# A change to a kernel

A Trainium2 kernel in Tile for eight cores. Each change is traced through the code before it is run; then its result is given, and at the end why.

## The inputs

From the reference program:

~~~python
kernel_name = 'mk_flamingo_gated_d1_seqx_r4_aeed24'
~~~

The reference program's inputs, by name, type and shape, before any split over the cores:

~~~text
x: bfloat16 [16, 256, 256]
ctx_1024: bfloat16 [16, 256, 256]
g_xattn: bfloat16 [1]
g_ffn: bfloat16 [1]
L0_xattn_w_q: bfloat16 [256, 256]
L0_xattn_b_q: bfloat16 [256]
L0_xattn_w_k: bfloat16 [256, 256]
L0_xattn_b_k: bfloat16 [256]
L0_xattn_w_v: bfloat16 [256, 256]
L0_xattn_b_v: bfloat16 [256]
L0_xattn_w_o: bfloat16 [256, 256]
L0_xattn_b_o: bfloat16 [256]
L0_ffn_conf_w: bfloat16 [8, 256]
L0_ffn_conf_b: bfloat16 [8]
L0_ffn_gate_w: bfloat16 [8, 1024, 256]
L0_ffn_up_w: bfloat16 [8, 1024, 256]
L0_ffn_down_w: bfloat16 [8, 256, 1024]
L0_ffn_wealth: bfloat16 [8]
~~~

## The kernel

This version passes the check below. Parts that the changes do not touch are left out, as marked.

~~~python
import concourse.bass as bass
import concourse.tile as tile
from concourse import dve_ops, mybir
BF = mybir.dt.bfloat16
F16 = mybir.dt.float16
F32 = mybir.dt.float32
I32 = mybir.dt.int32
U32 = mybir.dt.uint32
ALU = mybir.AluOpType
ACTF = mybir.ActivationFunctionType
AX = mybir.AxisListType
PSUM = bass.MemoryType.PSUM
ENGS = [mybir.EngineType.PE, mybir.EngineType.Activation, mybir.EngineType.DVE]
GROUPS = [list(range(8))]
ALL8 = ("core_a", "core_b", "hbm")
def input_shard_spec():
    return {
        "x": (ALL8, None, None),
        "ctx_1024": (ALL8, None, None),
        "L0_ffn_gate_w": (None, ALL8, None),
        "L0_ffn_up_w": (None, ALL8, None),
        "L0_ffn_down_w": (None, None, ALL8),
    }
def kernel(tc, ins, outs):
    nc = tc.nc
    from contextlib import ExitStack
    with ExitStack() as es:
        sb = es.enter_context(tc.tile_pool(name="sb", bufs=1))
        es.enter_context(tc.manual_schedule(engines=set(ENGS) | {mybir.EngineType.Pool}))
        es1 = es.enter_context(ExitStack())
        p1 = es1.enter_context(tc.tile_pool(name="p1", bufs=1))
        wk = es1.enter_context(tc.tile_pool(name="wk", bufs=2))
        def row(ap):
            return ap.rearrange("(o n) -> o n", o=1)
        x_sb = sb.tile([128, 4, 256], BF, name="x_sb")
        ctx_sb = p1.tile([128, 4, 256], BF, name="ctx_sb")
        wnat = {n: p1.tile([128, 2, 256], BF, name=f"wnat_{n}") for n in "qkvo"}
        gate_sb = p1.tile([128, 8, 256], BF, name="gate_sb")
        up_sb = p1.tile([128, 8, 256], BF, name="up_sb")
        down_sb = p1.tile([128, 8, 2, 128], BF, name="down_sb")
        def load_w(eng, n):
            eng.dma_start(out=wnat[n][:], in_=ins[f"L0_xattn_w_{n}"][:].rearrange("(o p) d -> p o d", p=128))
# ... lines 43 to 46 left out
        misc = sb.tile([1, 32], BF, name="misc")
        nc.vector.memset(misc[:], 0.0)
        conf_sb = sb.tile([8, 256], BF, name="conf_sb")
        brow = {}
        for n in ("q", "k"):
            brow[n] = sb.tile([1, 16, 32], BF, name=f"brow_{n}")
# ... lines 53 to 56 left out
        table = sb.tile([1, 2], F32, name="table")
# ... lines 58 to 65 left out
        bocol = sb.tile([128, 2], BF, name="bocol")
        nc.sync.dma_start(out=bocol[:], in_=ins["L0_xattn_b_o"][:].rearrange("(c p) -> p c", p=128))
        brow["o"] = sb.tile([1, 1, 256], BF, name="brow_o")
        nc.sync.dma_start(out=brow["o"][:, 0, :], in_=row(ins["L0_xattn_b_o"][:]))
        ball = p1.tile([128, 1, 256], BF, name="ball")
        nc.sync.dma_start(out=ball[:, 0, :], in_=row(ins["L0_xattn_b_v"][:]).to_broadcast([128, 256]))
        load_w(nc.sync, "o")
        nc.scalar.dma_start(out=gate_sb[:], in_=ins["L0_ffn_gate_w"][:].rearrange("e p d -> p e d"))
        nc.sync.dma_start(out=up_sb[:], in_=ins["L0_ffn_up_w"][:].rearrange("e p d -> p e d"))
        nc.sync.dma_start(out=down_sb[:], in_=ins["L0_ffn_down_w"][:].rearrange("e (o p) i -> p e o i", p=128))
        identf = sb.tile([128, 128], F32, name="identf")
        ident = sb.tile([128, 128], BF, name="ident")
        nc.gpsimd.memset(identf[:], 0.0)
        nc.gpsimd.affine_select(out=identf[:], in_=identf[:], compare_op=ALU.not_equal, fill=1.0, base=0, pattern=[[-1, 128]], channel_multiplier=1)
        ones = sb.tile([1, 128], BF, name="ones")
        nc.vector.memset(ones[:], 1.0)
        onesf = sb.tile([1, 128], F32, name="onesf")
        nc.vector.memset(onesf[:], 1.0)
        mhalf = sb.tile([128, 2], F32, name="mhalf")
        nc.vector.memset(mhalf[:], -0.5)
        wT = {}
        for n in ("q", "k"):
            wT[n] = p1.tile([128, 2, 16, 32], BF, name=f"wT_{n}")
            nc.vector.memset(wT[n][:], 0.0)
        va, mpad = [], []
        for b in range(2):
            va.append(p1.tile([128, 2, 16, 17], BF, name=f"va{b}"))
            nc.gpsimd.memset(va[b][:, :, :, 16:17], 1.0)
            mpad.append(p1.tile([128, 2, 16, 32], BF, name=f"mpad{b}"))
            nc.vector.memset(mpad[b][:], 0.0)
        nc.vector.tensor_copy(out=ident[:], in_=identf[:])
        iota8 = sb.tile([128, 2, 2, 8], F32, name="iota8")
        nc.gpsimd.iota(iota8[:], pattern=[[0, 2], [0, 2], [1, 8]], base=0, channel_multiplier=0, allow_small_or_imprecise_dtypes=True)
        pre = sb.tile([128, 4, 16], F32, name="pre")
        nc.gpsimd.memset(pre[:], 0.0)
        slots = sb.tile([128, 1024], F16, name="slots")
        nc.gpsimd.iota(slots[:], pattern=[[1, 1024]], base=1, channel_multiplier=0, allow_small_or_imprecise_dtypes=True)
        onesb = sb.tile([128, 128], BF, name="onesb")
        nc.gpsimd.memset(onesb[:], 1.0)
        tri = sb.tile([128, 128], BF, name="tri")
        nc.gpsimd.affine_select(out=tri[:], in_=onesb[:], compare_op=ALU.is_gt, fill=0.0, base=0, pattern=[[1, 128]], channel_multiplier=-1)
        all_w = [sb.tile([128, 8, 1536], BF, name=f"all_w{k}") for k in range(4)]
        with tc.tile_pool(name="ps1", bufs=1, space=PSUM) as ps:
            def pE(shape=(128, 512), dt=F32):
                return ps.tile(list(shape), dt, name="pE", tag="E", bufs=3)
            def pM():
                return ps.tile([128, 2, 256], F32, name="pM", tag="M", bufs=3)
            def pX(shape, dt=F32):
                return ps.tile(list(shape), dt, name="pX", tag="X", bufs=1)
            def ln_stats(src):
                st = wk.tile([128, 2, 6], F32, name="ln_st", tag="ln_st")
                mv = wk.tile([128, 2, 2], F32, name="ln_mv", tag="ln_mv")
                rs = wk.tile([128, 2], F32, name="ln_rs", tag="ln_rs")
                for i in range(2):
                    nc.vector.bn_stats(out=st[:, i, :], in_=src[:, i, :])
                for i in range(2):
                    nc.vector.bn_aggr(out=mv[:, i, :], in_=st[:, i, :])
                nc.vector.tensor_scalar(rs[:], mv[:, :, 1], 1e-5, None, ALU.add)
                nc.gpsimd.tensor_tensor(out=rs[:], in0=rs[:], in1=mhalf[:], op=ALU.pow)
                return mv, rs
            def turn_tokens(dst, src, b):
                pt = pE((128, 2, 256), BF)
                for qt in range(2):
                    for ib in range(2):
                        nc.tensor.transpose(pt[:, ib, qt * 128:(qt + 1) * 128], src[:, 2 * b + qt, ib * 128:(ib + 1) * 128], ident[:])
                nc.scalar.copy(out=dst[:, :, b * 256:(b + 1) * 256], in_=pt[:])
            def turn_w(n, pt):
                for ib in range(2):
                    for ob in range(2):
                        nc.tensor.transpose(pt[:, ib, ob * 128:(ob + 1) * 128], wnat[n][:, ob, ib * 128:(ib + 1) * 128], ident[:])
                if n in ("q", "k"):
                    nc.vector.tensor_copy(out=wT[n][:, :, :, 0:16], in_=pt[:].rearrange("p i (h d) -> p i h d", d=16))
                else:
                    wT[n] = p1.tile([128, 2, 256], BF, name=f"wT_{n}")
                    nc.scalar.copy(out=wT[n][:], in_=pt[:])
            xn = p1.tile([128, 4, 256], BF, name="xn")
            xT = p1.tile([128, 2, 512], BF, name="xT")
            xnT = p1.tile([128, 2, 512], BF, name="xnT")
            ctxT = p1.tile([128, 2, 512], BF, name="ctxT")
            qp = p1.tile([128, 4, 512], BF, name="qp")
            kp = p1.tile([128, 4, 512], BF, name="kp")
# ... lines 147 to 151 left out
            for b in range(2):
                mv, rs = stats[b]
                for i in range(2):
                    nc.vector.tensor_scalar(xn[:, 2 * b + i, :], x_sb[:, 2 * b + i, :], mv[:, i, 0:1], rs[:, i:i + 1], ALU.subtract, ALU.mult)
            turn_w("k", pE((128, 2, 256), BF))
            turn_w("q", pE((128, 2, 256), BF))
            pcol = pX((128, 8))
            for i, n in enumerate(("q", "k")):
                for g in range(4):
                    nc.tensor.matmul(pcol[:, i * 4 + g:i * 4 + g + 1], lhsT=brow[n][:, g * 4:(g + 1) * 4, :].rearrange("p h d -> p (h d)"), rhs=ones[:, 0:1], start=True, stop=True)
            bcol = sb.tile([128, 8], F32, name="bcol")
            nc.vector.tensor_scalar(bcol[:, 0:4], pcol[:, 0:4], 0.25, None, ALU.mult)
            nc.vector.tensor_copy(out=bcol[:, 4:8], in_=pcol[:, 4:8])
            for b in range(2):
                turn_tokens(xnT, xn, b)
            def proj(n, g, src):
                pe = pE()
                for ib in range(2):
                    nc.tensor.matmul(pe[:], lhsT=wT[n][:, ib, g * 4:(g + 1) * 4, :].rearrange("p h d -> p (h d)"), rhs=src[:, ib, :], start=(ib == 0), stop=(ib == 1))
                if n == "q":
                    nc.scalar.activation(out=qp[:, g, :], in_=pe[:], func=ACTF.Identity, bias=bcol[:, g:g + 1], scale=0.25)
                else:
                    nc.vector.tensor_scalar(kp[:, g, :], pe[:], bcol[:, 4 + g:5 + g], None, ALU.add)
            def proj_v(b):
                pv = pE((128, 2, 256))
                for kt in range(2):
                    for ib in range(2):
                        nc.tensor.matmul(pv[:, kt, :], lhsT=ctxT[:, ib, b * 256 + kt * 128:b * 256 + (kt + 1) * 128], rhs=wT["v"][:, ib, :], start=(ib == 0), stop=(ib == 1))
                nc.vector.tensor_tensor(out=va[b][:, :, :, 0:16], in0=pv[:].rearrange("p t (h d) -> p t h d", d=16),
                                        in1=ball[:].to_broadcast([128, 2, 256]).rearrange("p t (h d) -> p t h d", d=16), op=ALU.add)
            my_w = [p1.tile([128, 1536], BF, name=f"my_w{k}") for k in range(4)]
            def turn_expert(e, copy):
                pt = pE((128, 768), BF)
                for ib in range(2):
                    nc.tensor.transpose(pt[:, ib * 128:(ib + 1) * 128], gate_sb[:, e, ib * 128:(ib + 1) * 128], ident[:])
                for ib in range(2):
                    nc.tensor.transpose(pt[:, 256 + ib * 128:256 + (ib + 1) * 128], up_sb[:, e, ib * 128:(ib + 1) * 128], ident[:])
                for ib in range(2):
                    nc.tensor.transpose(pt[:, 512 + ib * 128:512 + (ib + 1) * 128], down_sb[:, e, ib, :], ident[:])
                copy(out=my_w[e // 2][:, (e % 2) * 768:(e % 2 + 1) * 768], in_=pt[:])
            mpads, pms, qas, pxs, pas, atts = {}, {}, {}, {}, {}, {}
            def at(i):
                return i // 4, i % 4, slice((i // 4) * 256, (i // 4 + 1) * 256)
            def scores(i, jp):
                b, g, bq = at(i)
                for j in (2 * jp, 2 * jp + 1):
                    pms[i, j] = pM()
                for qt in range(2):
                    for j in (2 * jp, 2 * jp + 1):
                        r = slice(32 * j, 32 * j + 32)
                        nc.tensor.matmul(pms[i, j][:, qt, :], lhsT=qp[r, g, b * 256 + qt * 128:b * 256 + (qt + 1) * 128], rhs=kp[r, g, bq], start=True, stop=True)
            def rowmax(i, j):
                b, g, bq = at(i)
                nc.vector.tensor_reduce(out=mpad[b][:, :, g * 4 + j, 16:17].rearrange("p t o -> p (t o)"), in_=pms.pop((i, j))[:], axis=AX.X, op=ALU.max, negate=True)
            def turn_max(i):
                b, g, bq = at(i)
                mt = pX((128, 256), BF)
                for qt in range(2):
                    nc.tensor.transpose(mt[:, qt * 128:(qt + 1) * 128], mpad[b][:, qt, g * 4:(g + 1) * 4, :].rearrange("p h d -> p (h d)"), ident[:])
                qas[i] = mt
            def shift_q(i):
                b, g, bq = at(i)
                mt = qas[i]
                qas[i] = wk.tile([128, 256], BF, name="qa", tag="qa")
                nc.vector.tensor_tensor(out=qas[i][:], in0=mt[:], in1=qp[:, g, bq], op=ALU.add)
            def exps(i, jp):
                b, g, bq = at(i)
                pes = {j: pE((128, 2, 256)) for j in (2 * jp, 2 * jp + 1)}
                for kb in range(2):
                    for j in pes:
                        r = slice(32 * j, 32 * j + 32)
                        nc.tensor.matmul(pes[j][:, kb, :], lhsT=kp[r, g, b * 256 + kb * 128:b * 256 + (kb + 1) * 128], rhs=qas[i][r, :], start=True, stop=True)
                for j in pes:
                    pxs[i, j] = wk.tile([128, 2, 256], BF, name="pexp", tag="pexp", bufs=8)
                    nc.scalar.activation(out=pxs[i, j][:], in_=pes[j][:], func=ACTF.Exp)
            def weighted(i):
                b, g, bq = at(i)
                if g % 2 == 0:
                    pas[i // 2] = ps.tile([128, 2, 2, 4, 17], F32, name="pa", tag="P", bufs=1)
                pa = pas[i // 2]
                for j in range(4):
                    px = pxs.pop((i, j))
                    for qt in range(2):
                        for kb in range(2):
                            nc.tensor.matmul(pa[:, g % 2, qt, j, :], lhsT=px[:, kb, qt * 128:(qt + 1) * 128], rhs=va[b][:, kb, g * 4 + j, :], start=(kb == 0), stop=(kb == 1))
            def normalise(i):
                b, g, bq = at(i)
                pa = pas[i // 2]
                if g == 1:
                    atts[b] = p1.tile([128, 2, 256], BF, name=f"att{b}")
                rc = wk.tile([128, 2, 2, 4, 1], F32, name="rc", tag="rc")
                nc.vector.reciprocal(out=rc[:], in_=pa[:, :, :, :, 16:17])
                for qt in range(2):
                    nc.vector.tensor_tensor(
                        out=atts[b][:, qt, (g - 1) * 64:(g + 1) * 64].rearrange("p (a h d) -> p a h d", a=2, d=16),
                        in0=pa[:, :, qt, :, 0:16], in1=rc[:, :, qt].to_broadcast([128, 2, 4, 16]), op=ALU.mult)
            cst = {}
            def split3(src, n):
                parts = sb.tile([128, 3, 2, 8], BF, name=f"{n}_parts")
                rest = sb.tile([128, 2, 8], F32, name=f"{n}_rest")
                nc.gpsimd.tensor_copy(out=parts[:, 0], in_=src)
                nc.gpsimd.tensor_tensor(out=rest[:], in0=src, in1=parts[:, 0], op=ALU.subtract)
                nc.gpsimd.tensor_copy(out=parts[:, 1], in_=rest[:])
                nc.gpsimd.tensor_tensor(out=parts[:, 2], in0=rest[:], in1=parts[:, 1], op=ALU.subtract)
                return parts
            def prep0():
                miscf = sb.tile([1, 32], F32, name="miscf")
                nc.scalar.copy(out=miscf[:], in_=misc[:])
                conf_f = sb.tile([8, 256], F32, name="conf_f")
                nm = sb.tile([8, 1], F32, name="nm")
                nc.scalar.activation(out=conf_f[:], in_=conf_sb[:], func=ACTF.Copy, accum_out=nm[:])
                nc.gpsimd.tensor_scalar(nm[:], nm[:], 1.0 / 256.0, None, ALU.mult)
                nc.gpsimd.tensor_scalar(conf_f[:], conf_f[:], nm[:], None, ALU.subtract)
                cst.update(miscf=miscf, conf_f=conf_f)
            def prep1():
                pm = pX((128, 32))
                nc.tensor.matmul(pm[:], lhsT=onesf[:], rhs=cst["miscf"][:], start=True, stop=True)
                tg = sb.tile([128, 2], F32, name="tg")
                nc.scalar.activation(out=tg[:], in_=pm[:, 0:2], func=ACTF.Tanh)
                cbw = sb.tile([128, 2, 8], F32, name="cbw")
                nc.scalar.copy(out=cbw[:, 0, :], in_=pm[:, 8:16])
                nc.scalar.activation(out=cbw[:, 1, :], in_=pm[:, 16:24], func=ACTF.Copy, scale=0.5)
                cst.update(tg=tg, cbw=cbw)
            def prep2():
                pc = pX((128, 2, 8))
                for ib in range(2):
                    nc.tensor.transpose(pc[:, ib, :], cst["conf_f"][:, ib * 128:(ib + 1) * 128], identf[0:8, 0:8])
                confT = sb.tile([128, 2, 8], F32, name="confT")
                nc.scalar.copy(out=confT[:], in_=pc[:])
                cst.update(confp=split3(confT[:], "conf"))
            def prep3():
                pw = pX((128, 7, 8))
                for db in range(2):
                    for i, (ob, n) in enumerate((ob, n) for ob in range(2) for n in range(3)):
                        nc.tensor.matmul(pw[:, db, :], lhsT=wnat["o"][:, ob, db * 128:(db + 1) * 128], rhs=cst["confp"][:, n, ob, :], start=(i == 0), stop=(i == 5))
                for t in range(4):
                    for i, (ib, n) in enumerate((ib, n) for ib in range(2) for n in range(3)):
                        nc.tensor.matmul(pw[:, 2 + t, :], lhsT=xT[:, ib, t * 128:(t + 1) * 128], rhs=cst["confp"][:, n, ib, :], start=(i == 0), stop=(i == 5))
                for i, (ib, n) in enumerate((ib, n) for ib in range(2) for n in range(3)):
                    nc.tensor.matmul(pw[:, 6, :], lhsT=bocol[:, ib:ib + 1].to_broadcast([128, 128]), rhs=cst["confp"][:, n, ib, :], start=(i == 0), stop=(i == 5))
                lx = sb.tile([128, 7, 8], F32, name="lx")
                nc.scalar.copy(out=lx[:], in_=pw[:])
                lb = sb.tile([128, 1, 8], F32, name="lb")
                nc.scalar.activation(out=lb[:, 0, :], in_=pw[:, 6, :], func=ACTF.Copy, scale=cst["tg"][:, 0:1])
                cst.update(wcp=split3(lx[:, 0:2, :], "wc"))
                nc.gpsimd.tensor_tensor(out=lx[:, 2:6, :], in0=lx[:, 2:6, :], in1=lb[:].to_broadcast([128, 4, 8]), op=ALU.add)
                cst.update(lx=lx[:, 2:6, :])
            def prep4():
                turn_w("o", pX((128, 2, 256), BF))
            x1 = sb.tile([128, 4, 256], F32, name="x1")
            xb = sb.tile([128, 4, 256], BF, name="xb")
            w12 = sb.tile([128, 4, 2], F32, name="w12")
            oh = sb.tile([128, 4, 2, 8], BF, name="oh")
            sel = sb.tile([128, 4, 8], BF, name="sel")
            warm = sb.tile([128, 2], F32, name="warm")
            aTs, lns, tops, pos_, pts = {}, {}, {}, {}, {}
            def out0(b, halves=(0, 1)):
                if halves[0] == 0:
                    pts[b] = pX((128, 2, 256), BF)
                    aTs[b] = wk.tile([128, 2, 256], BF, name="aT", tag="aT")
                for ib in halves:
                    for qt in range(2):
                        nc.tensor.transpose(pts[b][:, ib, qt * 128:(qt + 1) * 128], atts[b][:, qt, ib * 128:(ib + 1) * 128], ident[:])
                nc.scalar.copy(out=aTs[b][:, halves[0]:halves[-1] + 1], in_=pts[b][:, halves[0]:halves[-1] + 1])
            def out1(b, between=None):
                po = ps.tile([128, 2, 256], F32, name="po", tag="P", bufs=1) if b == 0 else pM()
                ts = slice(2 * b, 2 * b + 2)
                nc.tensor.matmul(po[:], lhsT=ones[:], rhs=brow["o"][:].to_broadcast([1, 2, 256]), start=True, stop=False)
                if between:
                    between()
                for qt in range(2):
                    for ib in range(2):
                        nc.tensor.matmul(po[:, qt, :], lhsT=aTs[b][:, ib, qt * 128:(qt + 1) * 128], rhs=wT["o"][:, ib, :], start=False, stop=(qt == 1 and ib == 1))
                def rest():
                    nc.vector.scalar_tensor_tensor(out=x1[:, ts, :], in0=po[:], scalar=cst["tg"][:, 0:1], in1=x_sb[:, ts, :], op0=ALU.mult, op1=ALU.add)
                return rest
            def out1s(b):
                lns[b] = ln_stats(x1[:, 2 * b:2 * b + 2, :])
            def out2a(b):
                tg, cbw, lx = cst["tg"], cst["cbw"], cst["lx"]
                ts = slice(2 * b, 2 * b + 2)
                pl = pX((128, 2, 8)) if b == 0 else ps.tile([128, 2, 8], F32, name="pl", tag="P", bufs=1)
                for i in range(2):
                    for m, (ib, n) in enumerate((ib, n) for ib in range(2) for n in range(3)):
                        nc.tensor.matmul(pl[:, i, :], lhsT=aTs[b][:, ib, i * 128:(i + 1) * 128], rhs=cst["wcp"][:, n, ib, :], start=(m == 0), stop=(m == 5))
                bids = wk.tile([128, 2, 8], F32, name="bids", tag="bids")
                tops[b] = bids
                def rest():
                    mv, rs = lns[b]
                    nc.vector.scalar_tensor_tensor(out=bids[:], in0=pl[:], scalar=tg[:, 0:1], in1=lx[:, ts, :], op0=ALU.mult, op1=ALU.add)
                    for i in range(2):
                        nc.vector.scalar_tensor_tensor(out=bids[:, i, :], in0=bids[:, i, :], scalar=rs[:, i:i + 1], in1=cbw[:, 0, :], op0=ALU.mult, op1=ALU.add)
                    nc.scalar.activation(out=bids[:], in_=bids[:], func=ACTF.Tanh, scale=0.5)
                    if b == 0:
                        second_norm(b, nc.gpsimd)
                return rest
            def second_norm(b, eng):
                mv, rs = lns[b]
                for i in range(2):
                    eng.tensor_scalar(xb[:, 2 * b + i, :], x1[:, 2 * b + i, :], mv[:, i, 0:1], rs[:, i:i + 1], ALU.subtract, ALU.mult)
            def out3(b):
                tg, cbw = cst["tg"], cst["cbw"]
                bids = tops[b]
                ts = slice(2 * b, 2 * b + 2)
                nc.vector.scalar_tensor_tensor(out=bids[:], in0=bids[:], scalar=1.0, in1=cbw[:, 1:2, :].to_broadcast([128, 2, 8]), op0=ALU.add, op1=ALU.mult)
                top = wk.tile([128, 2, 8], F32, name="top", tag="top")
                idx = wk.tile([128, 2, 8], U32, name="idx", tag="idx")
                for i in range(2):
                    nc.vector.max(out=top[:, i, :], in_=bids[:, i, :])
                for i in range(2):
                    nc.vector.max_index(out=idx[:, i, :], in_max=top[:, i, :], in_values=bids[:, i, :])
                idxf = wk.tile([128, 2, 2, 1], F32, name="idxf", tag="idxf")
                nc.vector.tensor_copy(out=idxf[:], in_=idx[:, :, 0:2].rearrange("p t (k o) -> p t k o", o=1))
                nc.vector.tensor_tensor(out=oh[:, ts], in0=iota8[:], in1=idxf[:].to_broadcast([128, 2, 2, 8]), op=ALU.is_equal)
                nc.vector.tensor_tensor(out=sel[:, ts, :], in0=oh[:, ts, 0, :], in1=oh[:, ts, 1, :], op=ALU.add)
                dw = sb.tile([128, 2, 1], F32, name=f"dw{b}")
                nc.vector.tensor_tensor(out=dw[:], in0=top[:, :, 1:2], in1=top[:, :, 0:1], op=ALU.subtract)
                nc.scalar.activation(out=dw[:], in_=dw[:], func=ACTF.Exp)
                if b == 1:
                    second_norm(b, nc.vector)
                    nc.scalar.activation(out=warm[:], in_=dw[:, :, 0], func=ACTF.Silu)
                def weights():
                    nc.vector.tensor_scalar(w12[:, ts, 0:1], dw[:], 1.0, None, ALU.add)
                    nc.vector.reciprocal(out=w12[:, ts, 0:1], in_=w12[:, ts, 0:1])
                    nc.vector.tensor_tensor(out=w12[:, ts, 1:2], in0=dw[:], in1=w12[:, ts, 0:1], op=ALU.mult)
                    nc.vector.tensor_scalar(w12[:, ts, :], w12[:, ts, :], tg[:, 1:2], None, ALU.mult)
                return weights
            prep0()
            for g in range(2):
# ... lines 381 to 390 left out
            rowmax(0, 2)
            turn_w("v", pE((128, 2, 256), BF))
            prep1()
            for e in range(8):
                turn_expert(e, nc.scalar.copy if e % 2 else nc.vector.tensor_copy)
                if e == 1:
                    scores(1, 0)
                    rowmax(0, 3)
                if e == 0:
                    prep2()
                if e == 4:
                    rowmax(1, 0)
                if e == 7:
                    prep3()
            proj_v(0)
            proj_v(1)
# ... lines 407 to 410 left out
            fill = {3: prep4, 5: lambda: out0(0)}
            late = []
            def settle():
                while late:
                    late.pop(0)()
            for i in range(7):
# ... lines 417 to 427 left out
                rowmax(i + 1, 2)
                if i > 0 and i % 2 == 0:
                    normalise(i - 1)
                if i == 6:
# ... lines 432 to 453 left out
            normalise(7)
            weights0()
            last = out1(1, lambda: out0(1, (1,)))
            early = out2a(1)
            last()
            out1s(1)
            early()
            weights1 = out3(1)
            pn = pX((128, 8))
            for t in range(4):
                nc.tensor.matmul(pn[:], lhsT=onesb[:], rhs=sel[:, t, :], start=(t == 0), stop=(t == 3))
            prk = pE((128, 4, 8))
            nc.tensor.matmul(prk[:].rearrange("p t e -> p (t e)"), lhsT=tri[:], rhs=sel[:].rearrange("p t e -> p (t e)"), start=True, stop=False)
            for t in range(3):
                nc.tensor.matmul(prk[:, t + 1:4, :], lhsT=onesb[:], rhs=sel[:, t:t + 1, :].to_broadcast([128, 3 - t, 8]), start=False, stop=(t == 2))
            ns = sb.tile([128, 16], I32, name="ns")
            nc.vector.tensor_scalar(ns[:, 0:8], pn[:], 1.0, None, ALU.max)
            rk = sb.tile([128, 4, 8], F32, name="rk")
            nc.vector.scalar_tensor_tensor(out=rk[:], in0=prk[:], scalar=1.0, in1=sel[:], op0=ALU.add, op1=ALU.mult)
            nc.vector.tensor_copy(out=pre[:, 0, 8:16], in_=pn[:])
            why = "counts of 512 tokens, clamped to 1 or more, and their prefix sums"
            def load(i, lim, engines):
                return list(nc.values_load_multi_w_load_instructions(ns[0:1, 4 * i:4 * i + 4], engines=engines, min_val=lim[0], max_val=lim[1], skip_runtime_bounds_check_because=why)[1])
            num = load(0, (1, 512), ENGS) + load(1, (1, 512), ENGS)
            regs = {}
            for eng in (nc.vector, nc.tensor, nc.scalar):
                regs[eng] = [eng.shape_register(e) for e in range(8)]
                for e in range(0, 8, 4):
                    eng.move_shape(regs[eng][e:e + 4], [[(1, num[e + i])] for i in range(4)])
        es1.close()
        p2 = es.enter_context(tc.tile_pool(name="p2", bufs=1, reuse_waits="tile"))
        w2 = es.enter_context(tc.tile_pool(name="w2", bufs=2, reuse_waits="tile"))
        with tc.tile_pool(name="ps2", bufs=1, space=PSUM, reuse_waits="tile") as ps:
            ya = p2.tile([128, 1536], BF, name="ya")
            yb = p2.tile([128, 1536], BF, name="yb")
            yes = []
            for i in range(2):
                yes.append(p2.tile([128, 2, 512], BF, name=f"ye{i}"))
                nc.gpsimd.memset(yes[i][:], 0.0)
            picks, xgs = {}, {}
            yps = ps.tile([128, 2, 512], F32, name="yps", tag="y", bufs=1)
            def shaped(ap, eng, e):
                return ap.shape_from_register(regs[eng][e])
            def mark(e):
                picks[e] = w2.tile([128, 4, 512], BF, name="picks", tag="picks")
                for t in range(4):
                    nc.vector.tensor_scalar(shaped(picks[e][:, t, :], nc.vector, e), shaped(slots[:, 0:512], nc.vector, e), rk[:, t, e:e + 1], None, ALU.is_equal)
            def gather(e):
                px = [ps.tile([128, 512], F32, name="px", tag=tg_, bufs=3) for tg_ in "gu"]
                for t in range(4):
                    for ib in range(2):
                        nc.tensor.matmul(shaped(px[ib][:], nc.tensor, e), lhsT=xb[:, t, ib * 128:(ib + 1) * 128], rhs=shaped(picks[e][:, t, :], nc.tensor, e), start=(t == 0), stop=(t == 3))
                xgs[e] = w2.tile([128, 2, 512], BF, name="xg", tag="xg")
                nc.scalar.activation(out=shaped(xgs[e][:, 0, :], nc.scalar, e), in_=shaped(px[0][:], nc.scalar, e), func=ACTF.Copy)
                nc.vector.tensor_copy(out=shaped(xgs[e][:, 1, :], nc.vector, e), in_=shaped(px[1][:], nc.vector, e))
            wsel = p2.tile([128, 4, 1024], BF, name="wsel")
            wselT = p2.tile([128, 8, 512], BF, name="wselT")
            halves = {}
            def weigh(t, i):
                if i == 0:
                    halves[t] = w2.tile([128, 2, 1024], BF, name="half", tag="half", bufs=2)
                half = halves[t]
                nc.vector.tensor_scalar(half[:, i, :], slots[:], pos[:, t, i:i + 1], w12[:, t, i:i + 1], ALU.is_equal, ALU.mult)
                if i == 1:
                    nc.gpsimd.tensor_tensor(out=wsel[:, t, :], in0=half[:, 0, :], in1=half[:, 1, :], op=ALU.add)
            def turn(c):
                pt = ps.tile([128, 512], BF, name="pwT", tag="g", bufs=3)
                for t in range(4):
                    nc.tensor.transpose(pt[:, t * 128:(t + 1) * 128], wsel[:, t, c * 128:(c + 1) * 128], ident[:])
                nc.scalar.copy(out=wselT[:, c, :], in_=pt[:])
            mark(0)
            gather(0)
            off = []
            base = sb.tile([128, 1, 8], F32, name="base")
            place = sb.tile([128, 4, 1, 8], F32, name="place")
            pos = sb.tile([128, 4, 2], F32, name="pos")
            def places0():
                nc.vector.tensor_tensor(out=pre[:, 1, 8:16], in0=pre[:, 0, 7:15], in1=pre[:, 0, 6:14], op=ALU.add)
                nc.vector.tensor_tensor(out=pre[:, 2, 8:16], in0=pre[:, 1, 8:16], in1=pre[:, 1, 6:14], op=ALU.add)
                nc.vector.tensor_tensor(out=base[:, 0, :], in0=pre[:, 2, 8:16], in1=pre[:, 2, 4:12], op=ALU.add)
                nc.vector.tensor_copy(out=ns[:, 8:16], in_=base[:, 0, :])
                off.extend(load(2, (0, 1024), [mybir.EngineType.Pool]) + load(3, (0, 1024), [mybir.EngineType.Pool]))
            def places1():
                nc.vector.tensor_tensor(out=place[:, :, 0, :], in0=rk[:], in1=base[:].to_broadcast([128, 4, 8]), op=ALU.add)
                prod = sb.tile([128, 4, 2, 8], F32, name="prod")
                nc.vector.tensor_tensor(out=prod[:], in0=oh[:], in1=place[:].to_broadcast([128, 4, 2, 8]), op=ALU.mult)
                nc.vector.tensor_reduce(out=pos[:], in_=prod[:], axis=AX.X, op=ALU.add)
            pend = []
            def down(e, r, h):
                k, eo = e // 2, (e % 2) * 768
                for ob in range(2):
                    nc.tensor.matmul(shaped(yps[:, ob, :], nc.tensor, e), lhsT=all_w[k][:, r, eo + 512 + ob * 128:eo + 512 + (ob + 1) * 128], rhs=shaped(h[:], nc.tensor, e), start=(r == 0), stop=(r == 7))
                if r == 7:
                    ye = yes[e % 2]
                    nc.scalar.activation(out=shaped(ye[:, 0, :], nc.scalar, e), in_=shaped(yps[:, 0, :], nc.scalar, e), func=ACTF.Copy)
                    nc.vector.tensor_copy(out=shaped(ye[:, 1, :], nc.vector, e), in_=shaped(yps[:, 1, :], nc.vector, e))
                    nc.gpsimd.tensor_copy(out=ya[:, bass.ds(off[e], 512)], in_=ye[:, 0, :])
                    nc.gpsimd.tensor_copy(out=yb[:, bass.ds(off[e], 512)], in_=ye[:, 1, :])
            for e in range(8):
                k, eo = e // 2, (e % 2) * 768
                for r in range(8):
                    pg = ps.tile([128, 512], F32, name="pg", tag="g", bufs=3)
                    pu = ps.tile([128, 512], F32, name="pu", tag="u", bufs=3)
                    for ib in range(2):
                        nc.tensor.matmul(shaped(pg[:], nc.tensor, e), lhsT=all_w[k][:, r, eo + ib * 128:eo + (ib + 1) * 128], rhs=shaped(xgs[e][:, ib, :], nc.tensor, e), start=(ib == 0), stop=(ib == 1))
                    for ib in range(2):
                        nc.tensor.matmul(shaped(pu[:], nc.tensor, e), lhsT=all_w[k][:, r, eo + 256 + ib * 128:eo + 256 + (ib + 1) * 128], rhs=shaped(xgs[e][:, ib, :], nc.tensor, e), start=(ib == 0), stop=(ib == 1))
                    sg = w2.tile([128, 512], BF, name="sg", tag="sg", bufs=4)
                    nc.scalar.activation(out=shaped(sg[:], nc.scalar, e), in_=shaped(pg[:], nc.scalar, e), func=ACTF.Silu)
                    h = w2.tile([128, 512], BF, name="h", tag="h", bufs=6)
                    nc.vector.custom_op(dve_ops.TENSOR_MUL_SAT, out=shaped(h[:], nc.vector, e), in0=shaped(pu[:], nc.vector, e), in1=shaped(sg[:], nc.vector, e), s0=3e38, s1=-3e38)
                    pend.append((e, r, h))
                    keep = {2: 3, 3: 4, 4: 3}.get(r, 2)
                    while len(pend) > keep:
                        down(*pend.pop(0))
                    if r == 2 and e < 7:
                        mark(e + 1)
                    if r == 5 and e < 7:
                        gather(e + 1)
                    if e == 0 and r in (1, 3, 5):
                        (places0, places1, weights1)[r // 2]()
                    if e in (1, 2) and r % 2:
                        weigh(2 * e - 2 + r // 4, r // 2 % 2)
                    if e >= 4 and r in (3, 7):
                        turn(2 * (e - 4) + r // 4)
            while pend:
                down(*pend.pop(0))
            yn = p2.tile([128, 8, 2, 128], BF, name="yn")
            for c in range(8):
                pt = ps.tile([128, 2, 128], BF, name="pyn", tag="gu"[c % 2], bufs=3)
                for ob, y in enumerate((ya, yb)):
                    nc.tensor.transpose(pt[:, ob, :], y[:, c * 128:(c + 1) * 128], ident[:])
                if c % 2:
                    nc.scalar.copy(out=yn[:, c], in_=pt[:])
                else:
                    nc.vector.tensor_copy(out=yn[:, c], in_=pt[:])
            res = p2.tile([128, 4, 256], BF, name="res")
            for t in range(4):
                po = ps.tile([128, 256], F32, name="po", tag="gu"[t % 2], bufs=3)
                for c in range(8):
                    nc.tensor.matmul(po[:], lhsT=wselT[:, c, t * 128:(t + 1) * 128], rhs=yn[:, c].rearrange("p o d -> p (o d)"), start=(c == 0), stop=(c == 7))
                nc.vector.tensor_tensor(out=res[:, t, :], in0=po[:], in1=x1[:, t, :], op=ALU.add)
            every = p2.tile([128, 8, 1024], BF, name="every")
            with tc.collective(replica_groups=GROUPS, shared_outs=[every[:]], sems=1) as cc:
                inc = cc.remote_dma_broadcast_einops(every[:], res[:].rearrange("p t d -> p (t d)"), remote_sem=cc.sems[0], repeat="R p f -> S p R f")
                cc.wait_inc(cc.sems[0], inc, acquire=[every[:]])
            ov = outs[0][:].rearrange("(r b) (t p) d -> p r (b t) d", r=8, p=128)
            for r in range(8):
                eng = nc.sync if r % 2 == 0 else nc.scalar
                eng.dma_start(out=ov[:, r], in_=every[:, r, :].rearrange("p (t d) -> p t d", d=256))
~~~

## The check

Each version is built for the chip and then run in the instruction-level simulator with its race detector on. The run must end, and the outputs must be finite and agree with the reference within bounds. A version can fail by a data race, a semaphore race, a deadlock, NaN or inf, wrong values, a read of memory that it has not written, or a refusal by the build. The simulator fills memory that was never written with NaN and refuses most reads of bytes that still belong to an earlier tile. Tile gives a tile its slot at its first write; tiles of one tag take their slots in the order in which the code first writes them, while other ready work may be reordered; a deadlock over slots is found when the kernel is built.

## Change 1, to the kernel above

~~~diff
--- before.py
+++ after.py
@@ -96,10 +96,10 @@
         nc.vector.tensor_copy(out=ident[:], in_=identf[:])
         iota8 = sb.tile([128, 2, 2, 8], F32, name="iota8")
         nc.gpsimd.iota(iota8[:], pattern=[[0, 2], [0, 2], [1, 8]], base=0, channel_multiplier=0, allow_small_or_imprecise_dtypes=True)
-        pre = sb.tile([128, 4, 16], F32, name="pre")
+        pre = sb.tile([128, 2, 3, 16], F32, name="pre")
         nc.gpsimd.memset(pre[:], 0.0)
-        slots = sb.tile([128, 1024], F16, name="slots")
-        nc.gpsimd.iota(slots[:], pattern=[[1, 1024]], base=1, channel_multiplier=0, allow_small_or_imprecise_dtypes=True)
+        slots = sb.tile([128, 512], F16, name="slots")
+        nc.gpsimd.iota(slots[:], pattern=[[1, 512]], base=1, channel_multiplier=0, allow_small_or_imprecise_dtypes=True)
         onesb = sb.tile([128, 128], BF, name="onesb")
         nc.gpsimd.memset(onesb[:], 1.0)
         tri = sb.tile([128, 128], BF, name="tri")
@@ -371,11 +371,67 @@
                     second_norm(b, nc.vector)
                     nc.scalar.activation(out=warm[:], in_=dw[:, :, 0], func=ACTF.Silu)
                 def weights():
-                    nc.vector.tensor_scalar(w12[:, ts, 0:1], dw[:], 1.0, None, ALU.add)
-                    nc.vector.reciprocal(out=w12[:, ts, 0:1], in_=w12[:, ts, 0:1])
-                    nc.vector.tensor_tensor(out=w12[:, ts, 1:2], in0=dw[:], in1=w12[:, ts, 0:1], op=ALU.mult)
-                    nc.vector.tensor_scalar(w12[:, ts, :], w12[:, ts, :], tg[:, 1:2], None, ALU.mult)
+                    one = wk.tile([128, 2, 1], F32, name="one", tag="one")
+                    nc.gpsimd.memset(one[:], -1.0)
+                    nc.gpsimd.tensor_scalar(w12[:, ts, 0:1], dw[:], 1.0, None, ALU.add)
+                    nc.gpsimd.tensor_tensor(out=w12[:, ts, 0:1], in0=w12[:, ts, 0:1], in1=one[:], op=ALU.pow)
+                    nc.gpsimd.tensor_tensor(out=w12[:, ts, 1:2], in0=dw[:], in1=w12[:, ts, 0:1], op=ALU.mult)
+                    nc.gpsimd.tensor_scalar(w12[:, ts, :], w12[:, ts, :], tg[:, 1:2], None, ALU.mult)
                 return weights
+            rk = sb.tile([128, 4, 8], F32, name="rk")
+            pos = sb.tile([128, 4, 2], F32, name="pos")
+            ns = sb.tile([128, 4, 8], I32, name="ns")
+            cnt = sb.tile([128, 2, 8], F32, name="cnt")
+            base = sb.tile([128, 2, 1, 8], F32, name="base")
+            def rank(b):
+                ts = slice(2 * b, 2 * b + 2)
+                pn = pX((128, 2, 8)) if b == 0 else pE((128, 2, 8))
+                for t in range(2):
+                    nc.tensor.matmul(pn[:, 1, :], lhsT=onesb[:], rhs=sel[:, 2 * b + t, :], start=(t == 0), stop=(t == 1))
+                for t in range(2 * b + 2):
+                    nc.tensor.matmul(pn[:, 0, :], lhsT=onesb[:], rhs=sel[:, t, :], start=(t == 0), stop=(t == 2 * b + 1))
+                prk = pM()[:, 0, 0:16].rearrange("p (t e) -> p t e", e=8)
+                nc.tensor.matmul(prk, lhsT=tri[:], rhs=sel[:, ts, :], start=True, stop=False)
+                for t in range(2 * b):
+                    nc.tensor.matmul(prk, lhsT=onesb[:], rhs=sel[:, t:t + 1, :].to_broadcast([128, 2, 8]), start=False, stop=False)
+                nc.tensor.matmul(prk[:, 1, :], lhsT=onesb[:], rhs=sel[:, 2 * b, :], start=False, stop=True)
+                if b == 1:
+                    nc.vector.tensor_scalar(ns[:, 0, :], pn[:, 0, :], 1.0, None, ALU.max)
+                nc.vector.scalar_tensor_tensor(out=rk[:, ts, :], in0=prk, scalar=1.0, in1=sel[:, ts, :], op0=ALU.add, op1=ALU.mult)
+                nc.vector.tensor_copy(out=pre[:, b, 0, 8:16], in_=pn[:, 1, :])
+            def place(b):
+                ts = slice(2 * b, 2 * b + 2)
+                add = lambda o, i, j: nc.gpsimd.tensor_tensor(out=o, in0=i, in1=j, op=ALU.add)
+                add(pre[:, b, 1, 8:16], pre[:, b, 0, 7:15], pre[:, b, 0, 6:14])
+                add(pre[:, b, 2, 8:16], pre[:, b, 1, 8:16], pre[:, b, 1, 6:14])
+                add(base[:, b, 0, :], pre[:, b, 2, 8:16], pre[:, b, 2, 4:12])
+                nc.gpsimd.tensor_copy(out=ns[:, 2 + b, :], in_=base[:, b, 0, :])
+                if b == 0:
+                    nc.gpsimd.tensor_copy(out=ns[:, 1, :], in_=pre[:, 0, 0, 8:16])
+                else:
+                    nc.gpsimd.tensor_tensor(out=base[:, 1, 0, :], in0=base[:, 1, 0, :], in1=pre[:, 0, 0, 8:16], op=ALU.subtract)
+                pl = wk.tile([128, 2, 1, 8], F32, name="pl", tag="pl")
+                prod = wk.tile([128, 2, 2, 8], F32, name="prod", tag="prod")
+                add(pl[:, :, 0, :], rk[:, ts, :], base[:, b].to_broadcast([128, 2, 8]))
+                nc.gpsimd.tensor_tensor(out=prod[:], in0=oh[:, ts], in1=pl[:].to_broadcast([128, 2, 2, 8]), op=ALU.mult)
+                for i in (4, 2, 1):
+                    add(prod[:, :, :, 0:i], prod[:, :, :, 0:i], prod[:, :, :, i:2 * i])
+                nc.gpsimd.tensor_copy(out=pos[:, ts, :], in_=prod[:, :, :, 0])
+            wselT = [sb.tile([128, 4, 256], BF, name=f"wselT{b}") for b in range(2)]
+            wsel = [sb.tile([128, 2, 512], BF, name=f"wsel{b}") for b in range(2)]
+            halves = {}
+            def weigh(b, t, k):
+                if k == 0:
+                    halves[b, t] = sb.tile([128, 2, 512], BF, name=f"half{t}", tag=f"half{t}")
+                half = halves[b, t]
+                nc.vector.tensor_scalar(half[:, k, :], slots[:], pos[:, 2 * b + t, k:k + 1], w12[:, 2 * b + t, k:k + 1], ALU.is_equal, ALU.mult)
+                if k == 1:
+                    nc.gpsimd.tensor_tensor(out=wsel[b][:, t, :], in0=half[:, 0, :], in1=half[:, 1, :], op=ALU.add)
+            def turn(b, cp, pt):
+                for c in range(2):
+                    for t in range(2):
+                        nc.tensor.transpose(pt[:, c, t * 128:(t + 1) * 128], wsel[b][:, t, (2 * cp + c) * 128:(2 * cp + c + 1) * 128], ident[:])
+                nc.scalar.copy(out=wselT[b][:, 2 * cp:2 * cp + 2, :], in_=pt[:])
             prep0()
             for g in range(2):
                 proj("k", g, ctxT)
@@ -396,18 +452,16 @@
                 if e == 1:
                     scores(1, 0)
                     rowmax(0, 3)
-                if e == 0:
-                    prep2()
                 if e == 4:
                     rowmax(1, 0)
-                if e == 7:
-                    prep3()
-            proj_v(0)
-            proj_v(1)
             with tc.collective(replica_groups=GROUPS, shared_outs=[w[:] for w in all_w], sems=4) as cc:
                 for k in range(4):
                     inc = cc.remote_dma_broadcast_einops(all_w[k][:], my_w[k][:], remote_sem=cc.sems[k], repeat="R p f -> S p R f")
                     cc.wait_inc(cc.sems[k], inc, acquire=[all_w[k][:]])
+            prep2()
+            proj_v(0)
+            proj_v(1)
+            prep3()
             fill = {3: prep4, 5: lambda: out0(0)}
             late = []
             def settle():
@@ -451,41 +505,40 @@
             out0(1, (0,))
             weights0 = out3(0)
             weighted(7)
+            rank(0)
             normalise(7)
             weights0()
             last = out1(1, lambda: out0(1, (1,)))
             early = out2a(1)
+            place(0)
             last()
             out1s(1)
             early()
             weights1 = out3(1)
-            pn = pX((128, 8))
-            for t in range(4):
-                nc.tensor.matmul(pn[:], lhsT=onesb[:], rhs=sel[:, t, :], start=(t == 0), stop=(t == 3))
-            prk = pE((128, 4, 8))
-            nc.tensor.matmul(prk[:].rearrange("p t e -> p (t e)"), lhsT=tri[:], rhs=sel[:].rearrange("p t e -> p (t e)"), start=True, stop=False)
-            for t in range(3):
-                nc.tensor.matmul(prk[:, t + 1:4, :], lhsT=onesb[:], rhs=sel[:, t:t + 1, :].to_broadcast([128, 3 - t, 8]), start=False, stop=(t == 2))
-            ns = sb.tile([128, 16], I32, name="ns")
-            nc.vector.tensor_scalar(ns[:, 0:8], pn[:], 1.0, None, ALU.max)
-            rk = sb.tile([128, 4, 8], F32, name="rk")
-            nc.vector.scalar_tensor_tensor(out=rk[:], in0=prk[:], scalar=1.0, in1=sel[:], op0=ALU.add, op1=ALU.mult)
-            nc.vector.tensor_copy(out=pre[:, 0, 8:16], in_=pn[:])
+            rank(1)
             why = "counts of 512 tokens, clamped to 1 or more, and their prefix sums"
             def load(i, lim, engines):
-                return list(nc.values_load_multi_w_load_instructions(ns[0:1, 4 * i:4 * i + 4], engines=engines, min_val=lim[0], max_val=lim[1], skip_runtime_bounds_check_because=why)[1])
-            num = load(0, (1, 512), ENGS) + load(1, (1, 512), ENGS)
+                vals = []
+                for j in range(2):
+                    vals += nc.values_load_multi_w_load_instructions(ns[0:1, i, 4 * j:4 * j + 4], engines=engines, min_val=lim[0], max_val=lim[1], skip_runtime_bounds_check_because=why)[1]
+                return vals
+            num = load(0, (1, 512), ENGS)
             regs = {}
             for eng in (nc.vector, nc.tensor, nc.scalar):
                 regs[eng] = [eng.shape_register(e) for e in range(8)]
                 for e in range(0, 8, 4):
                     eng.move_shape(regs[eng][e:e + 4], [[(1, num[e + i])] for i in range(4)])
+            weights1()
+            place(1)
+            weigh(0, 0, 0)
+            weigh(0, 0, 1)
+            weigh(0, 1, 0)
+            weigh(0, 1, 1)
         es1.close()
         p2 = es.enter_context(tc.tile_pool(name="p2", bufs=1, reuse_waits="tile"))
         w2 = es.enter_context(tc.tile_pool(name="w2", bufs=2, reuse_waits="tile"))
         with tc.tile_pool(name="ps2", bufs=1, space=PSUM, reuse_waits="tile") as ps:
-            ya = p2.tile([128, 1536], BF, name="ya")
-            yb = p2.tile([128, 1536], BF, name="yb")
+            yc = [p2.tile([128, 2, 768], BF, name=f"yc{b}") for b in range(2)]
             yes = []
             for i in range(2):
                 yes.append(p2.tile([128, 2, 512], BF, name=f"ye{i}"))
@@ -497,7 +550,7 @@
             def mark(e):
                 picks[e] = w2.tile([128, 4, 512], BF, name="picks", tag="picks")
                 for t in range(4):
-                    nc.vector.tensor_scalar(shaped(picks[e][:, t, :], nc.vector, e), shaped(slots[:, 0:512], nc.vector, e), rk[:, t, e:e + 1], None, ALU.is_equal)
+                    nc.vector.tensor_scalar(shaped(picks[e][:, t, :], nc.vector, e), shaped(slots[:], nc.vector, e), rk[:, t, e:e + 1], None, ALU.is_equal)
             def gather(e):
                 px = [ps.tile([128, 512], F32, name="px", tag=tg_, bufs=3) for tg_ in "gu"]
                 for t in range(4):
@@ -506,38 +559,10 @@
                 xgs[e] = w2.tile([128, 2, 512], BF, name="xg", tag="xg")
                 nc.scalar.activation(out=shaped(xgs[e][:, 0, :], nc.scalar, e), in_=shaped(px[0][:], nc.scalar, e), func=ACTF.Copy)
                 nc.vector.tensor_copy(out=shaped(xgs[e][:, 1, :], nc.vector, e), in_=shaped(px[1][:], nc.vector, e))
-            wsel = p2.tile([128, 4, 1024], BF, name="wsel")
-            wselT = p2.tile([128, 8, 512], BF, name="wselT")
-            halves = {}
-            def weigh(t, i):
-                if i == 0:
-                    halves[t] = w2.tile([128, 2, 1024], BF, name="half", tag="half", bufs=2)
-                half = halves[t]
-                nc.vector.tensor_scalar(half[:, i, :], slots[:], pos[:, t, i:i + 1], w12[:, t, i:i + 1], ALU.is_equal, ALU.mult)
-                if i == 1:
-                    nc.gpsimd.tensor_tensor(out=wsel[:, t, :], in0=half[:, 0, :], in1=half[:, 1, :], op=ALU.add)
-            def turn(c):
-                pt = ps.tile([128, 512], BF, name="pwT", tag="g", bufs=3)
-                for t in range(4):
-                    nc.tensor.transpose(pt[:, t * 128:(t + 1) * 128], wsel[:, t, c * 128:(c + 1) * 128], ident[:])
-                nc.scalar.copy(out=wselT[:, c, :], in_=pt[:])
             mark(0)
             gather(0)
-            off = []
-            base = sb.tile([128, 1, 8], F32, name="base")
-            place = sb.tile([128, 4, 1, 8], F32, name="place")
-            pos = sb.tile([128, 4, 2], F32, name="pos")
-            def places0():
-                nc.vector.tensor_tensor(out=pre[:, 1, 8:16], in0=pre[:, 0, 7:15], in1=pre[:, 0, 6:14], op=ALU.add)
-                nc.vector.tensor_tensor(out=pre[:, 2, 8:16], in0=pre[:, 1, 8:16], in1=pre[:, 1, 6:14], op=ALU.add)
-                nc.vector.tensor_tensor(out=base[:, 0, :], in0=pre[:, 2, 8:16], in1=pre[:, 2, 4:12], op=ALU.add)
-                nc.vector.tensor_copy(out=ns[:, 8:16], in_=base[:, 0, :])
-                off.extend(load(2, (0, 1024), [mybir.EngineType.Pool]) + load(3, (0, 1024), [mybir.EngineType.Pool]))
-            def places1():
-                nc.vector.tensor_tensor(out=place[:, :, 0, :], in0=rk[:], in1=base[:].to_broadcast([128, 4, 8]), op=ALU.add)
-                prod = sb.tile([128, 4, 2, 8], F32, name="prod")
-                nc.vector.tensor_tensor(out=prod[:], in0=oh[:], in1=place[:].to_broadcast([128, 4, 2, 8]), op=ALU.mult)
-                nc.vector.tensor_reduce(out=pos[:], in_=prod[:], axis=AX.X, op=ALU.add)
+            POOL = [mybir.EngineType.Pool]
+            n0, off0, off1 = load(1, (0, 256), POOL), load(2, (0, 512), POOL), load(3, (0, 512), POOL)
             pend = []
             def down(e, r, h):
                 k, eo = e // 2, (e % 2) * 768
@@ -547,8 +572,8 @@
                     ye = yes[e % 2]
                     nc.scalar.activation(out=shaped(ye[:, 0, :], nc.scalar, e), in_=shaped(yps[:, 0, :], nc.scalar, e), func=ACTF.Copy)
                     nc.vector.tensor_copy(out=shaped(ye[:, 1, :], nc.vector, e), in_=shaped(yps[:, 1, :], nc.vector, e))
-                    nc.gpsimd.tensor_copy(out=ya[:, bass.ds(off[e], 512)], in_=ye[:, 0, :])
-                    nc.gpsimd.tensor_copy(out=yb[:, bass.ds(off[e], 512)], in_=ye[:, 1, :])
+                    nc.gpsimd.tensor_copy(out=yc[0][:, :, bass.ds(off0[e], 256)], in_=ye[:, :, 0:256])
+                    nc.gpsimd.tensor_copy(out=yc[1][:, :, bass.ds(off1[e], 256)], in_=ye[:, :, bass.ds(n0[e], 256)])
             for e in range(8):
                 k, eo = e // 2, (e % 2) * 768
                 for r in range(8):
@@ -570,29 +595,31 @@
                         mark(e + 1)
                     if r == 5 and e < 7:
                         gather(e + 1)
-                    if e == 0 and r in (1, 3, 5):
-                        (places0, places1, weights1)[r // 2]()
-                    if e in (1, 2) and r % 2:
-                        weigh(2 * e - 2 + r // 4, r // 2 % 2)
-                    if e >= 4 and r in (3, 7):
-                        turn(2 * (e - 4) + r // 4)
+                    if e == 1 and r in (3, 7):
+                        turn(0, r // 4, ps.tile([128, 2, 256], BF, name="pwT", tag="g", bufs=3))
+                    if e in (2, 3) and r in (3, 7):
+                        weigh(1, e - 2, r // 4)
+                    if e == 5 and r in (3, 7):
+                        turn(1, r // 4, ps.tile([128, 2, 256], BF, name="pwT", tag="g", bufs=3))
             while pend:
                 down(*pend.pop(0))
-            yn = p2.tile([128, 8, 2, 128], BF, name="yn")
-            for c in range(8):
-                pt = ps.tile([128, 2, 128], BF, name="pyn", tag="gu"[c % 2], bufs=3)
-                for ob, y in enumerate((ya, yb)):
-                    nc.tensor.transpose(pt[:, ob, :], y[:, c * 128:(c + 1) * 128], ident[:])
-                if c % 2:
-                    nc.scalar.copy(out=yn[:, c], in_=pt[:])
-                else:
-                    nc.vector.tensor_copy(out=yn[:, c], in_=pt[:])
             res = p2.tile([128, 4, 256], BF, name="res")
-            for t in range(4):
-                po = ps.tile([128, 256], F32, name="po", tag="gu"[t % 2], bufs=3)
-                for c in range(8):
-                    nc.tensor.matmul(po[:], lhsT=wselT[:, c, t * 128:(t + 1) * 128], rhs=yn[:, c].rearrange("p o d -> p (o d)"), start=(c == 0), stop=(c == 7))
-                nc.vector.tensor_tensor(out=res[:, t, :], in0=po[:], in1=x1[:, t, :], op=ALU.add)
+            for b in range(2):
+                yn = p2.tile([128, 2, 2, 256], BF, name=f"yn{b}")
+                for cp in range(2):
+                    pt = ps.tile([128, 2, 256], BF, name="pyn", tag="gu"[cp], bufs=3)
+                    for c in range(2):
+                        for ob in range(2):
+                            nc.tensor.transpose(pt[:, c, ob * 128:(ob + 1) * 128], yc[b][:, ob, (2 * cp + c) * 128:(2 * cp + c + 1) * 128], ident[:])
+                    if cp:
+                        nc.scalar.copy(out=yn[:, cp], in_=pt[:])
+                    else:
+                        nc.vector.tensor_copy(out=yn[:, cp], in_=pt[:])
+                for t in range(2):
+                    po = ps.tile([128, 256], F32, name="po", tag="gu"[t], bufs=3)
+                    for c in range(4):
+                        nc.tensor.matmul(po[:], lhsT=wselT[b][:, c, t * 128:(t + 1) * 128], rhs=yn[:, c // 2, c % 2, :], start=(c == 0), stop=(c == 3))
+                    nc.vector.tensor_tensor(out=res[:, 2 * b + t, :], in0=po[:], in1=x1[:, 2 * b + t, :], op=ALU.add)
             every = p2.tile([128, 8, 1024], BF, name="every")
             with tc.collective(replica_groups=GROUPS, shared_outs=[every[:]], sems=1) as cc:
                 inc = cc.remote_dma_broadcast_einops(every[:], res[:].rearrange("p t d -> p (t d)"), remote_sem=cc.sems[0], repeat="R p f -> S p R f")
~~~

### Trace

**Step 1. The diff in its order.**
- `pre` becomes [128, 2, 3, 16] and `slots` becomes 512 wide.
- `weights()` moves from `nc.vector` to `nc.gpsimd`, with a new `one` tile and `pow`.
- Functions new or rewritten here: `rank(b)` (PSUM tags X or E, and M), `place(b)`, `weigh` and `turn`. Tiles of `sb`, new, moved or reshaped: `rk`, `pos`, `ns` [128,4,8], `cnt`, `base`, `wselT`, `wsel`, `half0`, `half1`.
- `prep2`, `proj_v` and `prep3` move behind the weight collective.
- In the tail, `rank(0)` follows `weighted(7)`, `place(0)` follows `out2a(1)`, and then come `rank(1)`, `weights1()`, `place(1)` and four `weigh` calls. `load` takes a row of `ns`.
- In the expert phase, `ya`/`yb` become `yc[b]` [128,2,768]. Three groups of Pool values are loaded. The copies, turns and final combine go per half of the tokens.

**Step 2. `pre`, `base` and the counts.** `rank(b)` writes `pre[:, b, 0, 8:16]` and columns 0 to 7 stay 0 from the memset. The first add gives c[e-1]+c[e-2], the second c[e-1..e-4], the third c[e-1..e-8]. This is the exclusive prefix sum. For e=0 it reads columns 7, 6 and 4, all zero. For b=1, `ns[:, 3, :]` is copied from `base` before n0 is subtracted, so the offset is the unshifted one. A token of half 1 has a global rank of n0 plus its local rank; subtracting n0 gives the local position plus the base. The values agree with `slots`, which begin at 1.

**Step 3. Bounds of the new copies.** Each half has 256 tokens with two experts each: 512 assignments, at most 256 per expert. `off0[e]` is at most 512, and 512+256=768 is the width of `yc`. `n0[e]` is at most 256, and 256+256=512 is the width of `ye`. Stale columns written by expert e past its count are overwritten by later experts, since the offsets grow by exactly the counts. Positions 0 to 511 end up covered. The columns of `ye` past the count were zeroed or hold earlier finite results. This closes.

**Step 4. Accumulation groups in `rank`.** Do `pn[:, 1, :]` and `pn[:, 0, :]` disturb each other in one bank? The first group ends before the second starts. The Trainium skill's PSUM page states that `first_mm` clears bits and not data, so the finished sum stays. In `prk`, one start over all 16 columns sets their bits; the later matmuls add, the last to `prk[:, 1, :]` only. For b=1 two broadcast additions over both tiles supply the ranks of half 0. The numbers are right.

**Step 5. Engines and operands.** Everything in `place` and `weights` is in SBUF: `dw`, `tg`, `rk`, `oh`, `base`. No Pool instruction touches PSUM. `prk` and `pn` are read by `nc.vector`, each instruction with one PSUM tensor input. `one` holds -1.0, so the `pow` forms the reciprocal of 1+dw.

**Step 6. Space.** Growth in `sb` is 4096 for `wselT`, 4096 for `wsel` and 4096 for the halves, less 1024 for `slots`. A rough total with `all_w` (98304), `p1` near 61000 and `wk` near 12500 comes to about 201000 of about 212,800 bytes. It is not within 5 KiB of the limit on what is printed. The PSUM tags are E 3, M 3, X 1, P 1: all eight banks, none spare.

**Step 7. The moved preparation.** `prep2` writes `cst["confp"]` before `prep3` reads it, and `prep1` has already written `tg`. `prep4` takes its X tile in trip 3, later than `prep3`. Each of these X tiles is written and read inside its own call. The lines around the first `turn_max` are left out. Nothing printed is broken here.

**Step 8. Tag X around `rank(0)`.** The printed order of the tail is `out0(1, (0,))`, `weights0 = out3(0)`, `weighted(7)`, `rank(0)`, `normalise(7)`, `weights0()`, `last = out1(1, lambda: out0(1, (1,)))`.
- `out0(1, (0,))` has `halves[0] == 0`, so it runs `pts[b] = pX((128, 2, 256), BF)`. Its two transposes write `pts[1][:, 0, ...]`, which takes the only X slot (`bufs=1`).
- `out3(0)` and `weighted(7)` take nothing from X.
- `rank(0)` runs `pn = pX((128, 2, 8)) if b == 0`. Its first matmul into `pn[:, 1, :]` is the first write of a new X tile, so it needs the slot back.

Is `pts[1]` finished by then? `out0(1, (1,))` has `halves[0] == 1`, so it allocates nothing. It runs `nc.tensor.transpose(pts[b][:, ib, ...], atts[b][:, qt, ib * 128:...])` with ib=1 and then `nc.scalar.copy(... pts[b][:, 1:2])`. These accesses are to the same tile `pts[1]`, and they come later in the code than `rank(0)`.

**Step 9. Can another order save it?** A tile's release depends on all its accessors, so the slot is freed only after the ib=1 transposes and their copy. Those transposes stand behind `rank(0)`'s matmuls on the TensorE queue, and `manual_schedule` covers PE in code order. The matmul waits for the release, and the release waits for a TensorE instruction behind it. The ib=1 transposes also cannot be placed before `normalise(7)`, which writes columns 128 to 255 of `atts[1]` (g=3: (3-1)*64 to 256) and itself follows `rank(0)` in the code. In the version before, the next printed X tile was the old `pn` after `out3(1)`, with both halves of `pts[1]` already copied. The cycle is therefore new.

**Step 10. The remaining places.** `rank(1)` takes its `pn` from E, and the `pM` tile of `rank` completes inside its call; `po` for b=1 is read by `last()` before `rank(1)` takes its M tile. `pl` in PSUM under tag P and `pl` in `wk` are in different pools. `half0` and `half1` with one buffer are reused in trips e=2 and 3, after the first halves' adds. `turn(0, ...)` at e=1 reads `wsel[0]`, filled before `es1.close()`. No other cycle appears.

**Step 11. Weighing.** Arithmetic, bounds, engines and rough space hold. The one fault is the single X slot, held by `pts[1]` across `rank(0)`. It does not depend on timing or data and is met while slots are assigned in the build, before any value is computed. The forecast is a deadlock over the X slot.

Verdict before the run: it deadlocks (chance of passing: 3 in 100).

### Result

The version deadlocked.

~~~text
concourse.bass_interp.DeadlockException: Deadlock detected!
Tile pX_1044 (needed by I-1045, InstMatmult from kernel.py::390) is waiting for a slot of tag 'X' of pool 'ps1' (bufs=1); all of that tag's slots are held by pX_1009.
If the tiles on a line above must be live at the same time, raise bufs= for their tag or give some of them another tag.
Core 0, ins I-1046, InstMatmult from kernel.py::390 deadlocked waiting for instruction I-1045, InstMatmult from kernel.py::390 to start in instruction I-1046
Core 0, ins I-1047, InstMatmult from kernel.py::392 deadlocked waiting for instruction I-1046, InstMatmult from kernel.py::390 to start in instruction I-1047
Core 0, ins I-1048, InstMatmult from kernel.py::392 deadlocked waiting for instruction I-1047, InstMatmult from kernel.py::392 to start in instruction I-1048
Core 0, ins I-1048, InstMatmult from kernel.py::392 deadlocked waiting for instruction I-1046, InstMatmult from kernel.py::390 to start in instruction I-1048
Core 0, ins I-1050, InstMatmult from kernel.py::394 deadlocked waiting for instruction I-1048, InstMatmult from kernel.py::392 to start in instruction I-1050
Core 0, ins I-1051, InstMatmult from kernel.py::397 deadlocked waiting for instruction I-1050, InstMatmult from kernel.py::394 to start in instruction I-1051
Core 0, ins I-1052, InstTensorScalarPtr from kernel.py::400 deadlocked waiting for instruction I-1050, InstMatmult from kernel.py::394 to complete in instruction I-1052
Core 0, ins I-1052, InstTensorScalarPtr from kernel.py::400 deadlocked waiting for instruction I-1051, InstMatmult from kernel.py::397 to complete in instruction I-1052
Core 0, ins I-1053, InstTensorCopy from kernel.py::401 deadlocked waiting for instruction I-1048, InstMatmult from kernel.py::392 to complete in instruction I-1053
Core 0, ins I-1053, InstTensorCopy from kernel.py::401 deadlocked waiting for instruction I-1046, In
~~~

## Trying a fix

Steps 8 and 9 found this fault: `pX_1044`, wanted by matmul I-1045 at line 390, is `pn` of `rank(0)`, and the only X slot's holder `pX_1009` is `pts[1]`. The message's last line is cut. `rank(0)` needs a slot from another tag, such as E.

~~~diff
--- before.py
+++ after.py
@@ -386,5 +386,5 @@
             def rank(b):
                 ts = slice(2 * b, 2 * b + 2)
-                pn = pX((128, 2, 8)) if b == 0 else pE((128, 2, 8))
+                pn = pE((128, 2, 8))
                 for t in range(2):
                     nc.tensor.matmul(pn[:, 1, :], lhsT=onesb[:], rhs=sel[:, 2 * b + t, :], start=(t == 0), stop=(t == 1))
~~~

The printed E tiles are short-lived: those of `exps(7)` end with their Exp activations, which need nothing behind `rank(0)`. No bank is added, and `pts[1]` keeps X until its second half is copied. Risks left are a fault hidden by this stop: three groups of eight Pool values, the dynamic slices of `ye` and `yc`, SBUF space of roughly 201000 bytes, and left-out lines. The printed arithmetic and bounds hold, so passing is likely. Chance of passing: 84 in 100.

The patched version passed the check.

The patched version passed, which bears out that `pn` of `rank(0)`, where it stands, could not share X's only slot with `pts[1]`. The patch cures the fault: the cycle is gone, `rank(0)` keeps its place, and the three E slots now also serve this tile. The pass also answers the forecast's worries over Pool values, slices and space for this check. The other tag could have gone to `pts[1]` instead, untested. The patched version was not run on a chip.

## Why change 1 failed

The next tile of a tag with `bufs=1` can be first written only after the last use of the tile that holds the slot. So no use of that tile, and nothing that such a use waits for, may stand behind that write in the queue of an in-order engine; here the second pair of transposes into `pts[1]` stood behind the first matmul of `rank(0)` on TensorE. This comes from Tile's slot rule, the kernel's own `bufs=1` and its `manual_schedule`, which covers PE in code order. Before the change, the next printed X tile after `out0(1, (0,))` was the old `pn`, behind `out0(1, (1,))` and its copy.

On a chip. The build stops while the instructions are being ordered, so no program exists and nothing reaches a chip.

The trace in hindsight. The forecast was right and by the right cause. Steps 8 and 9 decided it. Recounted, the ends of the new copies (512+256=768, 256+256=512), the prefix sums and the eight banks (3+3+1+1) hold. Step 6's space total is rough; step 7 leaves the X use around the first `turn_max` open, as its lines are not printed. The patched version, which differs from the failing one in a single line, passed the check with both as they were, and with the arithmetic, bounds and operands of steps 2 to 5 and the code of step 10.

To carry over. When a change inserts a call that takes a tile of a `bufs=1` tag, list the live tiles of that tag at that point, including one that an earlier call opened and a later closure, such as `lambda: out0(1, (1,))`, finishes.
